# A change to a kernel

A Trainium2 kernel in raw Bass. Each change is traced through the code before it is run; then its result is given, and at the end why.

## The inputs

From the reference program:

~~~python
kernel_name = 'mk_seq_postln_d1_jaxref_r8_17b564'
~~~

The reference program's inputs, by name, type and shape:

~~~text
L0_attn_x: float32 [16, 512, 128]
L0_attn_Wz: float32 [128, 256]
L0_attn_Win: float32 [128, 648]
L0_attn_Wzg: float32 [256, 512]
L0_attn_Wout: float32 [512, 128]
L0_attn_dt_bias: float32 [8]
L0_attn_A_log: float32 [8]
L0_attn_D_param: float32 [8]
L0_ffn_P_w: float32 [64, 128]
L0_ffn_U1: float32 [12, 64]
L0_ffn_U2: float32 [12, 64]
L0_ffn_U3: float32 [12, 64]
L0_ffn_W1: float32 [12, 512, 128]
L0_ffn_W2: float32 [12, 128, 512]
L0_ffn_b2: float32 [12, 128]
~~~

## The kernel

This version passes the check below. Parts that the changes do not touch are left out, as marked.

~~~python
from contextlib import ExitStack
import numpy as np
import concourse.bass as bass
from concourse import mybir
F32 = mybir.dt.float32
F32R = mybir.dt.float32r
I32 = mybir.dt.int32
U32 = mybir.dt.uint32
ALU = mybir.AluOpType
ACT = mybir.ActivationFunctionType
AX = mybir.AxisListType
P = 128
D = 128
NB, T = 16, 512
NC = T // P
H, HD, NS = 8, 64, 64
NQ = H // 2
DI = H * HD
DZ = 2 * D
NK = DZ // P
E, TOPK = 12, 3
HID = 512
NH = HID // P
NG = E * D // T
EG = E // NG
NR = 3
DTROW = 64
DWROW = 32
GROUPS = (1, 2, 2, 2, 2, 2, 2, 2, 1)
GR = len(GROUPS)
FIRST = tuple(sum(GROUPS[:g]) for g in range(GR + 1))
GB = max(GROUPS)
TT = GB * NC
WP = 2 * HID
ROUND = 1.5 * 2.0 ** 23
def tiles_of(g):
    return -(-((TOPK * GROUPS[g] * T + E * (P - 1)) // P) // 4) * 4
TG = max(tiles_of(g) for g in range(GR))
QUADS = [tiles_of(g) // 4 for g in range(GR)]
TILE0 = [sum(tiles_of(k) for k in range(g)) for g in range(GR + 1)]
XGL, HST, HBL, XPS, IDX, DWN, XQ = 2, 2, 2, 2, 3, 6, 2
LOROW = 32
LN_EPS = 1e-5
MIX_USES = (
# ... lines 45 to 57 left out
MIX_USE = {u[0]: n for n, u in enumerate(MIX_USES)}
NX = 3
class Product:
    def __init__(self, sem, name, counts, step=1):
        self.sem, self.name, self.step = sem, name, step
        self.before = [sum(counts[:u]) for u in range(len(counts) + 1)]
        self.done = 0
    def value(self, u, k=None):
        if u < 0:
            return 0
        return (self.before[u + 1] if k is None else self.before[u] + k) * self.step
def layer_program(nc, x, Wz, Win, Wzg, Wout, dt_bias, A_log, D_param, P_w, U1T, U2T, U3T, W1T, W2T, b2, out):
    ctx = ExitStack()
    with ctx:
        at = {}
        def sb(name, shape, dt=F32):
            at[name] = nc.sbuf_base
            return ctx.enter_context(nc.sbuf_tensor(name, shape, dt))
        def over(name, shape, dt, offset):
            return nc.alloc_sbuf_tensor_at(name, shape, dt, offset=offset)
# ... lines 78 to 89 left out
        ident4, upper = sb("ident4", [P, T]), sb("upper", [P, P])
        ident = ident4[:, 0:P]
        strict_r = sb("strict_r", [P, P], F32R)
        pick_f, pick = sb("pick_f", [P, H]), sb("pick", [P, H], F32R)
        rows_s, pairs = sb("rows_s", [P, T], F32R), sb("pairs", [P, DI], F32R)
        iota_i, iota_e = sb("iota_i", [P, TG], I32), sb("iota_e", [P, TG])
        bias_b, neg_a, d_b = sb("bias_b", [P, H]), sb("neg_a", [P, H]), sb("d_b", [P, H])
# ... lines 97 to 100 left out
        CT = sb("CT", [P, T])
# ... lines 102 to 137 left out
        em, wall = sb("em", [P, NC * NR, TOPK]), sb("wall", [P, TOPK, NC * NR])
        ssum, srec = sb("ssum", [P, NC * NR]), sb("srec", [P, NC * NR])
        dwpad = sb("dwpad", [P, NC, DWROW])
        dw2 = sb("dw2", [P, DWN, NC, E])
        M, run, run_new = sb("M", [P, NC, E]), sb("run", [P, E]), sb("run_new", [P, E])
        xbuf = yt[:, :].rearrange("p (c d) -> p c d", c=NC)
        st6, mv, nrm = sb("st6", [P, NC, 6]), sb("mv", [P, NC, 2]), sb("nrm", [P, 6, NC])
        st6o, mvo, nrmo = sb("st6o", [P, NC, 6]), sb("mvo", [P, NC, 2]), sb("nrmo", [P, 6, NC])
        norm_of = {"ln1": (st6, mv, nrm), "ln2": (st6o, mvo, nrmo)}
        rk, ixs = sb("rk", [P, TOPK, TT]), sb("ixs", [P, TOPK, TT], U32)
        wgt, pos_s = sb("wgt", [P, TOPK, TT]), sb("pos_s", [P, TOPK, TT])
        idx = sb("idx", [P, IDX, TOPK, TT], U32)
        cnt_t, cnt_q = sb("cnt_t", [P, E]), sb("cnt_q", [P, 8 + E])
        cum_a, cum_b, base = sb("cum_a", [P, 8 + E]), sb("cum_b", [P, 8 + E]), sb("base", [P, E])
        tab_f, tab = sb("tab_f", [1, TG]), sb("tab", [1, 2, TG], I32)
        arena = sb("arena", [P, 8 * T])
        ring = arena[:, 0:4 * T].rearrange("p (r t) -> p r t", r=4)
        zeros = arena[:, 6 * T:8 * T]
        xgl = [arena[:, i * T:(i + 1) * T].rearrange("p (j d) -> p j d", j=4) for i in range(XGL)]
        hst = [arena[:, (2 + i) * T:(3 + i) * T] for i in range(HST)]
        hbl = [arena[:, (4 + i) * T:(5 + i) * T] for i in range(HBL)]
        acc = [arena[:, (6 + i) * T:(7 + i) * T].rearrange("p (c d) -> p c d", c=NC) for i in range(2)]
        acc_odd = sb("acc_odd", [P, D])
        xps = sb("xps", [P, XPS, TOPK, D])
        xq_hi, xq_lo = sb("xq_hi", [P, XQ, 2 * P], F32R), sb("xq_lo", [P, XQ, 2 * P], F32R)
        gt_hi, gt_lo = sb("gt_hi", [P, T], F32R), sb("gt_lo", [P, T], F32R)
        xs = [nc.dram_tensor(f"xs{i}", (TG * P, D), F32, kind="Internal").ap() for i in range(2)]
        hs = [nc.dram_tensor(f"hs{i}", (TG * P, HID), F32, kind="Internal").ap() for i in range(2)]
        xbs = nc.dram_tensor("xbs", (NB, T, D), F32, kind="Internal").ap()
        xb = [ctx.enter_context(nc.psum_tensor(f"mix_bank{n}", [P, T], F32)) for n in range(NX)]
        turn_bank = ctx.enter_context(nc.psum_tensor("turn_bank", [P, T], F32))
        tp = [turn_bank[:, i * 2 * P:(i + 1) * 2 * P] for i in range(2)]
        hbank = ctx.enter_context(nc.psum_tensor("in_bank", [P, T], F32))
        yb = [ctx.enter_context(nc.psum_tensor(f"out_bank{n}", [P, T], F32)) for n in range(2)]
        rb = ctx.enter_context(nc.psum_tensor("row_bank", [P, T], F32))
        prods = {}
        def product(name, n, step=1):
            prods[name] = Product(ctx.enter_context(nc.semaphore(name)), name, [n] * NB, step)
        def group_product(name, counts, step=1):
            prods[name] = Product(ctx.enter_context(nc.semaphore(name)), name, counts, step)
        for name, n in dict(
            ps_xT=1, xT=1, xT_lo=1, ps_dtB=1, dt_raw=1, dt_v=15, dt_s=2, dt_q=1, a_split=1, ps_BC=1, BC=1,
            ps_z=NK, tanh=NK, silu=NK, silu_hi=NK, silu_lo=NK, ps_X=NC, Xd=NC, ps_zg=NQ, zg=NQ,
            ps_dA=1, dA=1, dA_hi=1, dA_lo=1, ecum=1, cum_hi=1, cum_lo=1, ps_G=1, Gm=1, ps_ends=1, ends=1, Xde=NC - 1,
            ps_st=2, state=NC - 1, st_tmp=NC - 2, ps_decb=NQ, ctd=NQ, ps_seg=H, scan=H, W=H,
            ps_yq=NQ, gated=NQ, ps_out=1, v=1,
            ln1_v=7, ln1_s=2, x1=1, ps_x1T=1, x1T=1, ps_lg=1, lg=1, rt_v=9, rt_m=1, rt_s=1, M=1, dwr=1, wgt=1,
            ps_rank=1, rk_v=1, rk=1, run=1, ps_dwT=1, dwT=1, ps_b2=1, xb=1,
            gelu=NC, ps_tg=NC, g_hi=NC, g_lo=NC, ps_y=NC * NG, comb=NC * (E + 1), ln2_v=7, ln2_s=2, o=1,
        ).items():
            product(name, n)
        product("x_in", 1, 16)
        product("xr", 1, 16)
        pairs_in = [2 * sum(QUADS)]
        tiles = [tiles_of(g) for g in range(GR)]
        for name, counts in dict(
            run_v=[n - 1 for n in GROUPS], ps_cnt=[1] * GR, pos_v=[12] * GR, pos=[1] * GR, tab_v=[3] * GR, tab=[1] * GR,
            scaled=[n * NC * TOPK for n in GROUPS], ps_tx=pairs_in, x_hi=pairs_in, x_lo=pairs_in, ps_h=tiles, h_out=tiles,
        ).items():
            group_product(name, counts)
        sems = {n: ctx.enter_context(nc.semaphore("set_" + n)) for n in
                ("mix_w", "win", "wbdt", "small", "decay_par", "ring0", "ring1", "ring2", "ring3",
                 "w_hi", "w_lo0", "w_lo1", "masks", "cast", "chain", "chain_d", "alog", "ps_r", "router", "pad", "zero_set", "zeroed",
                 "xgl0", "xgl1", "hst0", "hst1", "hbl0", "hbl1", "xps0", "xps1", "accl0", "accl1", "ost0", "ost1", "xst0")}
        waited = {}
        def wait(eng, name, b, k=None):
            p = prods[name]
            v = p.value(b, k)
            seen = waited.setdefault(id(eng), {})
            if v <= 0 or seen.get(name, 0) >= v:
                return
            seen[name] = v
            eng.wait_ge(p.sem, v)
        def landed(eng, name, n, size, each=1):
            if n < 0:
                return
            slot = f"{name}{n % size}"
            v = 16 * each * (n // size + 1)
            seen = waited.setdefault(id(eng), {})
            if seen.get(slot, 0) >= v:
                return
            seen[slot] = v
            eng.wait_ge(sems[slot], v)
        def alone(eng):
            eng.nop(nofuse=True)
        def sig(name, ins):
            p = prods[name]
            p.done += 1
            ins.then_inc(p.sem, p.step)
        def link(eng, name, b, ins, count):
            count[0] += 1
            sig(name, ins)
            wait(eng, name, b, count[0])
        def mm3(ps, pairs, start=True, stop=True, before=lambda j: None):
            last = None
            n = len(pairs)
            for j, (s_hi, s_lo, m_hi, m_lo) in enumerate(pairs):
                before(j)
                nc.tensor.matmul(ps, s_hi, m_hi, start=start and j == 0, stop=False)
                nc.tensor.matmul(ps, s_hi, m_lo, start=False, stop=False)
                last = nc.tensor.matmul(ps, s_lo, m_hi, start=False, stop=stop and j == n - 1)
            return last
        def mix_bank(b, use):
            n = MIX_USE[use]
            if n >= NX:
                before, owner = n - NX, b
            else:
                before, owner = max(m for m in range(len(MIX_USES)) if m % NX == n), b - 1
            _, reader, k = MIX_USES[before]
            wait(nc.tensor, reader, owner, k)
            return xb[n % NX]
        def bank_of(use):
            return xb[MIX_USE[use] % NX]
        tok = lambda c: slice(c * P, (c + 1) * P)
        PE, DVE, AC, PO, SP = nc.tensor, nc.vector, nc.scalar, nc.gpsimd, nc.sync
        NW = 2 * E
        CASTS = 9 + NC
        RING = 4
# ... lines 256 to 258 left out
        def w_tile(k):
            if k < E:
                return W1T[:, k, :], w1v[:, k, 0, :], w1v[:, k, 1, :], ring[:, k % RING, :]
            kc, g = divmod(k - E, NG)
            cols = slice(g * T, (g + 1) * T)
            return W2T[kc * P:(kc + 1) * P, cols], w2_hi[:, kc, cols], w2_lo[:, kc, cols], ring[:, k % RING, :]
        def load_expert_weights(k):
            if k >= RING:
                SP.wait_ge(sems["w_hi"], k - RING + 1)
                SP.wait_ge(sems[f"w_lo{k % 2}"], (k - RING) // 2 + 1)
                SP.wait_ge(sems[f"ring{k % RING}"], 16 * (k // RING))
            SP.dma_start(ring[:, k % RING, :], w_tile(k)[0]).then_inc(sems[f"ring{k % RING}"], 16)
        def setup(eng):
# ... lines 272 to 319 left out
            if eng is DVE:
# ... lines 321 to 327 left out
                for n, parts in enumerate((win_parts, z_parts)):
                    if n == 1:
                        DVE.wait_ge(sems["mix_w"], 32)
                        DVE.tensor_scalar(st_wzg, st_wzg, 0.5, None, ALU.mult).then_inc(sems["chain"], 1)
                        DVE.wait_ge(sems["chain"], 2)
                    for src, hi, _ in parts:
                        last = DVE.tensor_copy(hi, src)
                    last.then_inc(sems["chain"], 1)
                    DVE.wait_ge(sems["chain"], 1 + 2 * n)
                    for src, hi, lo in parts:
                        DVE.tensor_tensor(lo, src, hi.bitcast(F32), ALU.subtract).then_inc(sems["cast"], 1)
                st_x = st_win[:, 2 * NS + H:]
                DVE.wait_ge(sems["decay_par"], 48)
# ... lines 341 to 344 left out
                DVE.wait_ge(sems["chain_d"], 2)
                DVE.tensor_tensor(wxd_lo[:, :], st_x, wxd_hi[:, :].bitcast(F32), ALU.subtract).then_inc(sems["cast"], 1)
                DVE.wait_ge(sems["masks"], 18)
                DVE.tensor_copy(strict_r[:, :], strict).then_inc(sems["cast"], 1)
                DVE.tensor_copy(pick[:, :], pick_f[:, :]).then_inc(sems["cast"], 1)
                DVE.tensor_copy(pairs[:, :], pairs_f).then_inc(sems["cast"], 1)
                DVE.tensor_copy(iota_e[:, :], iota_i[:, :]).then_inc(sems["cast"], 1)
                for c in range(NC):
                    DVE.tensor_copy(rows_s[:, tok(c)], ctd[:, 0, 0:P]).then_inc(sems["cast"], 1)
                DVE.wait_ge(sems["cast"], CASTS)
            if eng is PE:
                PE.wait_ge(sems["masks"], 18)
        def neg_a_ready(eng):
            if eng is AC:
                AC.wait_ge(sems["decay_par"], 48)
                AC.activation(neg_a[:, :], neg_a[:, :], ACT.Exp).then_inc(sems["alog"], 1)
            if eng is DVE:
                DVE.wait_ge(sems["alog"], 1)
                DVE.tensor_scalar(neg_a[:, :], neg_a[:, :], -1.0, None, ALU.mult).then_inc(sems["chain"], 1)
        def router_product(eng):
            if eng is PE:
                PE.wait_ge(sems["small"], 16 * 6)
                PE.wait_ge(sems["pad"], 2)
                PE.matmul(rb[:, 0:NR * E], pw, ut[:, 0:NR * E], start=True, stop=True).then_inc(sems["ps_r"], 1)
            if eng is DVE:
                DVE.wait_ge(sems["ps_r"], 1)
                DVE.tensor_copy(router[:, :], rb[:, 0:NR * E]).then_inc(sems["router"], 1)
        def split_expert_weights(eng, ks):
            for k in ks:
                _, hi, lo, landing = w_tile(k)
                if eng is AC:
                    AC.wait_ge(sems[f"ring{k % RING}"], 16 * (k // RING + 1))
                    AC.copy(hi, landing).then_inc(sems["w_hi"], 1)
                if eng is SP and k + RING < NW:
                    load_expert_weights(k + RING)
                if eng is (PO, DVE)[k % 2]:
                    eng.wait_ge(sems["w_hi"], k + 1)
                    eng.tensor_tensor(lo, landing, hi.bitcast(F32), ALU.subtract).then_inc(sems[f"w_lo{k % 2}"], 1)
        def expert_weights_ready(eng, n):
            eng.wait_ge(sems["w_lo0"], n // 2)
            eng.wait_ge(sems["w_lo1"], n // 2)
            eng.wait_ge(sems["w_hi"], n)
        def mix_x(eng, b):
            if eng is PE:
                wait(PE, "x_in", b)
                ps = mix_bank(b, "xT")
                for c in range(NC):
                    last = PE.transpose(ps[:, tok(c)], x_in[:, c, :], ident[:, :])
                sig("ps_xT", last)
            if eng is AC:
                wait(AC, "ps_xT", b)
                wait(AC, "ps_yq", b - 1)
                wait(AC, "W", b - 1)
                AC.copy(xT_hi[:, :], bank_of("xT")[:, :])
                sig("xT", AC.copy(xT[:, :], bank_of("xT")[:, :]))
            if eng is DVE:
                wait(DVE, "xT", b)
                wait(DVE, "ps_yq", b - 1)
                sig("xT_lo", DVE.tensor_tensor(xT_lo[:, :], xT[:, :], xT_hi[:, :].bitcast(F32), ALU.subtract))
        def mix_dt(eng, b):
            if eng is PE:
# ... lines 406 to 428 left out
                def step(ins):
                    link(PO, "dt_v", b, ins, n)
                    alone(PO)
# ... lines 432 to 467 left out
        def mix_load_next(eng, b):
            if eng is SP:
                wait(SP, "ps_xT", b)
                sig("x_in", SP.dma_start(x_in[:, :, :], x_rows(b + 1)))
        def x_rows(b):
            return x[b].rearrange("(c p) d -> p c d", p=P)
# ... lines 474 to 488 left out
        def mix_silu_split(eng, b):
            for k in range(NK):
                if eng is AC:
                    wait(AC, "silu", b, k + 1)
                    wait(AC, "ps_yq", b - 1)
                    wait(AC, "state", b - 1)
                    sig("silu_hi", AC.copy(silu_hi[:, k, :], silu[:, k, :]))
                if eng is PO:
                    wait(PO, "silu_hi", b, k + 1)
                    sig("silu_lo", PO.tensor_tensor(silu_lo[:, k, :], silu[:, k, :], silu_hi[:, k, :].bitcast(F32),
                                                    ALU.subtract))
# ... lines 500 to 526 left out
        RATES, RATES_LO = slice(0, H), slice(LOROW, LOROW + H)
        CUM, CUM_LO = slice(DTROW, DTROW + H), slice(DTROW + LOROW, DTROW + LOROW + H)
        def inner(rows, sl):
            return rows[sl, :].rearrange("p (c t) -> p c t", c=NC)[:, :, 1:P]
# ... lines 531 to 602 left out
        def mix_states(eng, b):
            N = NQ * HD
            place = (("st01", 0, 1), ("st01", N, 1), ("st2", 0, 2))
            if eng is PE:
                for c, (use, at, _) in enumerate(place):
                    if c != 1:
                        wait(PE, "Xde", b, 2 if c == 0 else 3)
                        ps = mix_bank(b, use)
                    xv = Xde[:, c, :].rearrange("p (q j n) -> p j q n", j=2, n=HD)
# ... lines 612 to 631 left out
        def mix_decay(eng, b, h):
            q, j = divmod(h, 2)
            W = Wt[:, q % 2, j * T:(j + 1) * T]
# ... lines 635 to 649 left out
        def mix_from_start(eng, b, q):
# ... lines 651 to 656 left out
            if eng is DVE:
# ... lines 658 to 660 left out
                if b and place(b)[1] == 0:
                    wait(DVE, "pos", place(b)[0] - 1)
                    wait(DVE, "tab", place(b)[0] - 1)
                wait(DVE, "ps_yq", b if q >= 2 else b - 1, q - 1 if q >= 2 else None)
                sig("ctd", DVE.tensor_tensor(ctd[:, q % 2, :], bank_of(f"decb{q}")[:, 0:cols], CT[:, P:T], ALU.mult))
        def mix_y(eng, b, q):
# ... lines 667 to 704 left out
        def mix_residual(eng, b):
            if eng is SP:
                if b >= GB:
                    wait(SP, "xb", b - GB)
                    g, s = place(b - GB)
                    wait(SP, "scaled", g, TOPK * NC * (s + 1))
                sig("xr", SP.dma_start(x1g[:, b % GB, :, :], x_rows(b)))
# ... lines 712 to 746 left out
        def place(b):
            g = max(k for k in range(GR) if FIRST[k] <= b)
            return g, b - FIRST[g]
        def route_norm(eng, b):
            if eng is DVE:
                wait(DVE, "v", b)
            norm_stats(eng, b, "ln1", x1g[:, b % GB, :, :])
            norm_apply(eng, b, "ln1", x1g[:, b % GB, :, :], x1g[:, b % GB, :, :], "x1", lambda: None)
        def route_transpose(eng, b):
            g, s = place(b)
            if eng is PE:
# ... lines 758 to 761 left out
                for c in range(NC):
                    last = PE.transpose(rb[:, tok(c)], x1g[:, b % GB, c, :], ident[:, :])
                sig("ps_x1T", last)
            if eng is AC:
                wait(AC, "ps_x1T", b)
                landed(AC, "xst", b - 1, 1)
                sig("x1T", AC.copy(x1T, rb[:, :]))
        def route_logits(eng, b):
            g, s = place(b)
            if eng is PE:
                wait(PE, "x1T", b)
                for c in range(NC):
                    last = PE.matmul(rb[:, c * P:c * P + NR * E], x1T[:, tok(c)], router[:, :], start=True, stop=True)
                sig("ps_lg", last)
            if eng is AC:
                wait(AC, "ps_lg", b)
                wait(AC, "ps_yq", b)
                sig("lg", AC.copy(lg[:, :, :].rearrange("p (c r) e -> p c (r e)", c=NC),
                                  rb[:, :].rearrange("p (c n) -> p c n", c=NC)[:, :, 0:NR * E]))
        def route_weights(eng, b):
            g, s = place(b)
            G = NC * NR
            wide3 = [P, G, E]
            mine = slice(s * NC, (s + 1) * NC)
            if eng is DVE:
# ... lines 787 to 789 left out
                for i in range(G):
                    last = DVE.max(mx[:, i, :], lg[:, i, :])
                link(DVE, "rt_v", b, last, n)
                alone(DVE)
                wait(DVE, "rt_s", b - 1)
                sig("rt_m", DVE.tensor_tensor(em[:, :, :], mx[:, :, 0:TOPK], mx[:, :, 0:1].to_broadcast([P, G, TOPK]), ALU.subtract))
                for i in range(G):
                    last = DVE.max_index(ix[:, i, :], mx[:, i, :], lg[:, i, :])
# ... lines 798 to 830 left out
        def route_rank(eng, b):
# ... lines 832 to 846 left out
            if eng is DVE:
# ... lines 848 to 856 left out
                if s == 0:
                    wait(DVE, "ps_cnt", g - 1)
                    sig("run", DVE.tensor_reduce(run[:, :], by_expert, AX.X, ALU.add))
                else:
                    sig("run_v", DVE.tensor_reduce(run_new[:, :], by_expert, AX.X, ALU.add))
                    wait(DVE, "run_v", g, s)
                    wait(DVE, "run", b - 1)
                    sig("run", DVE.tensor_tensor(run[:, :], run[:, :], run_new[:, :], ALU.add))
        def route_rows(eng, b):
            if eng is PE:
                wait(PE, "dwr", b)
                wait(PE, "rk", b)
                alone(PE)
                for c in range(NC):
                    last = PE.transpose(rb[0:DWROW, tok(c)], dwpad[:, c, :], ident[:, :])
                sig("ps_dwT", last)
            if eng is AC:
                wait(AC, "ps_dwT", b)
                sig("dwT", AC.copy(dwT[:, :], rb[0:DWROW, :]))
        def route_b2(eng, b):
            g, s = place(b)
            if eng is PE:
                wait(PE, "dwT", b)
                for c in range(NC):
                    last = PE.matmul(rb[:, tok(c)], dwT[0:E, tok(c)], b2_sb[:, :], start=True, stop=True)
                sig("ps_b2", last)
            if eng is DVE:
# ... lines 884 to 889 left out
        def positions(eng, g):
            b = FIRST[g + 1] - 1
            nt = GROUPS[g] * NC
            if eng is PE:
                wait(PE, "run", b)
                wait(PE, "xb", b)
                sig("ps_cnt", PE.matmul(rb[:, 0:E], upper[:, P - 1:P].to_broadcast([P, P]), run[:, :], start=True, stop=True))
            if eng is DVE:
                n = [0]
                pad = slice(8, 8 + E)
                def back(buf, by):
                    return buf[:, 8 - by:8 - by + E]
                wait(DVE, "ps_cnt", g)
                link(DVE, "pos_v", g, DVE.tensor_scalar(cnt_t[:, :], rb[:, 0:E], 1.0 / P, 0.5 - 0.5 / P, ALU.mult, ALU.add), n)
                link(DVE, "pos_v", g, DVE.tensor_scalar(cnt_t[:, :], cnt_t[:, :], ROUND, None, ALU.add), n)
                link(DVE, "pos_v", g, DVE.tensor_scalar(cnt_q[:, pad], cnt_t[:, :], -ROUND, None, ALU.add), n)
                link(DVE, "pos_v", g, DVE.tensor_tensor(cum_a[:, pad], cnt_q[:, pad], back(cnt_q, 1), ALU.add), n)
                link(DVE, "pos_v", g, DVE.tensor_tensor(cum_b[:, pad], cum_a[:, pad], back(cum_a, 2), ALU.add), n)
                link(DVE, "pos_v", g, DVE.tensor_tensor(cum_a[:, pad], cum_b[:, pad], back(cum_b, 4), ALU.add), n)
                link(DVE, "pos_v", g, DVE.tensor_tensor(cum_b[:, pad], cum_a[:, pad], back(cum_a, 8), ALU.add), n)
                link(DVE, "pos_v", g, DVE.tensor_tensor(base[:, :], cum_b[:, pad], cnt_q[:, pad], ALU.subtract), n)
                link(DVE, "pos_v", g, DVE.tensor_scalar(base[:, :], base[:, :], float(P), -1.0, ALU.mult, ALU.add), n)
                wait(DVE, "rk", b)
                wait(DVE, "wgt", b)
                for k in range(TOPK):
                    last = DVE.tensor_tensor(pos_e[:, k, 0:nt, :], iota_e[:, 0:E].unsqueeze(1).to_broadcast([P, nt, E]),
                                             ixs[:, k, 0:nt].unsqueeze(2).to_broadcast([P, nt, E]), ALU.is_equal)
                link(DVE, "pos_v", g, last, n)
                for k in range(TOPK):
                    last = DVE.tensor_tensor(pos_e[:, k, 0:nt, :], pos_e[:, k, 0:nt, :],
                                             base[:, :].unsqueeze(1).to_broadcast([P, nt, E]), ALU.mult)
                link(DVE, "pos_v", g, last, n)
                link(DVE, "pos_v", g, DVE.tensor_reduce(pos_s[:, :, 0:nt], pos_e[:, :, 0:nt, :], AX.X, ALU.add), n)
                gathered(DVE, g - IDX)
                sig("pos", DVE.tensor_tensor(idx[:, g % IDX, :, 0:nt], pos_s[:, :, 0:nt], rk[:, :, 0:nt], ALU.add))
                m = [0]
                link(DVE, "tab_v", g, DVE.tensor_tensor(tab_e, iota_e[0:1, :].unsqueeze(2).to_broadcast([1, TG, E]),
                                                        cum_b[0:1, pad].unsqueeze(1).to_broadcast([1, TG, E]), ALU.is_ge), m)
                link(DVE, "tab_v", g, DVE.tensor_reduce(tab_f[:, :], tab_e, AX.X, ALU.add), m)
                link(DVE, "tab_v", g, DVE.tensor_scalar(tab_f[:, :], tab_f[:, :], float(E - 1), None, ALU.min), m)
                wait(DVE, "ps_h", g - 2)
                sig("tab", DVE.tensor_scalar(tab[:, g % 2, :], tab_f[:, :], float(WP), None, ALU.mult))
        def gathered(eng, g):
            if g >= 0:
                for n in range(FIRST[g + 1] * NC - HBL, FIRST[g + 1] * NC):
                    landed(eng, "hbl", n, HBL, TOPK)
        def slot_of(g, k, t):
            return bass.IndirectOffsetOnAxis(ap=idx[:, g % IDX, k, t:t + 1], axis=0)
        CLEARS = 2 * -(-TG // 8)
        def clear_slots(eng, n):
            if eng is SP:
                if n == 0:
                    SP.wait_ge(sems["zero_set"], 1)
                to, r0 = xs[n % 2], n // 2 * 8 * P
                r1 = min(r0 + 8 * P, TG * P)
                SP.dma_start(to[r0:r1, :].rearrange("(j p) d -> p j d", p=P),
                             zeros[:, 0:r1 - r0].rearrange("p (j d) -> p j d", d=D)).then_inc(sems["zeroed"], 16)
        def zeroed(eng):
            eng.wait_ge(sems["zeroed"], 16 * CLEARS)
        def scale_x(eng, g, t):
            s = FIRST[g] * NC + t
            if eng is AC:
                if t == 0:
                    wait(AC, "x1", FIRST[g + 1] - 1)
                    wait(AC, "wgt", FIRST[g + 1] - 1)
                landed(AC, "xps", s - XPS, XPS, TOPK)
                for k in range(TOPK):
                    sig("scaled", AC.activation(xps[:, s % XPS, k, :], x1g[:, (FIRST[g] + t // NC) % GB, t % NC, :], ACT.Copy, scale=wgt[:, k, t:t + 1]))
        def scatter_x(eng, g, t):
            s = FIRST[g] * NC + t
            if eng is PO:
                if t == 0:
                    wait(PO, "pos", g)
                    if g == 0:
                        zeroed(PO)
                    if g >= 2:
                        for q in range(QUADS[g - 2] - XGL, QUADS[g - 2]):
                            landed(PO, "xgl", sum(QUADS[:g - 2]) + q, XGL)
                wait(PO, "scaled", g, TOPK * (t + 1))
                for k in range(TOPK):
                    PO.indirect_dma_start(out=xs[g % 2][0:tiles_of(g) * P, :], out_offset=slot_of(g, k, t), in_=xps[:, s % XPS, k, :],
                                          in_offset=None).then_inc(sems[f"xps{s % XPS}"], 16)
        def load_slots(eng, g, q):
            n = sum(QUADS[:g]) + q
            if eng is SP:
                if q == 0:
                    for s in range(FIRST[g + 1] * NC - XPS, FIRST[g + 1] * NC):
                        landed(SP, "xps", s, XPS, TOPK)
                if n >= XGL:
                    landed(SP, "xgl", n - XGL, XGL)
                    wait(SP, "ps_tx", 0, 2 * (n - XGL + 1))
                if n == 0:
                    expert_weights_ready(SP, NW)
                SP.dma_start(xgl[n % XGL], xs[g % 2][q * T:(q + 1) * T, :].rearrange("(j p) d -> p j d", p=P)).then_inc(sems[f"xgl{n % XGL}"], 16)
        def turn_slots(eng, g, p):
            n = 2 * sum(QUADS[:g]) + p
            if eng is PE:
                landed(PE, "xgl", n // 2, XGL)
                wait(PE, "x_lo", 0, n)
                for j in range(2):
                    last = PE.transpose(tp[n % 2][:, tok(j)], xgl[n // 2 % XGL][:, 2 * (n % 2) + j, :], ident[:, :])
                sig("ps_tx", last)
        def split_slots(eng, g, p):
            n = 2 * sum(QUADS[:g]) + p
            hi, lo = xq_hi[:, n % XQ, :], xq_lo[:, n % XQ, :]
            if eng is AC:
                wait(AC, "ps_tx", 0, n + 1)
                if p >= XQ:
                    wait(AC, "ps_h", g, 2 * (p - XQ) + 2)
                else:
                    wait(AC, "ps_h", g - 1, 4 * QUADS[g - 1] + 2 * (p - XQ) + 2 if g else None)
                sig("x_hi", AC.copy(hi, tp[n % 2]))
            if eng is DVE:
                wait(DVE, "x_hi", 0, n + 1)
                sig("x_lo", DVE.tensor_tensor(lo, tp[n % 2], hi.bitcast(F32), ALU.subtract))
        def expert_in(eng, g, j):
            n = 2 * sum(QUADS[:g]) + j // 2
            if eng is PE:
                if j == 0:
                    wait(PE, "tab", g)
                    if g == 0:
                        expert_weights_ready(PE, E)
                at = PE.value_load(tab[0:1, g % 2, j:j + 1], min_val=0, max_val=(E - 1) * WP)
                wait(PE, "x_lo", 0, n + 1)
                wait(PE, "h_out", g - 1 if j == 0 else g, None if j == 0 else j)
                ps, hi, lo = hbank[:, :], xq_hi[:, n % XQ, tok(j % 2)], xq_lo[:, n % XQ, tok(j % 2)]
                PE.matmul(ps, hi, w1[:, bass.ds(at, HID)], start=True, stop=False)
                PE.matmul(ps, hi, w1[:, bass.ds(at + HID, HID)], start=False, stop=False)
                sig("ps_h", PE.matmul(ps, lo, w1[:, bass.ds(at, HID)], start=False, stop=True))
        def evict_in(eng, g, j):
            v = TILE0[g] + j
            if eng is AC:
                wait(AC, "ps_h", g, j + 1)
                if v == 0:
                    expert_weights_ready(AC, NW)
                landed(AC, "hst", v - HST, HST)
                sig("h_out", AC.copy(hst[v % HST], hbank[:, :]))
        def store_in(eng, g, j):
            v = TILE0[g] + j
            if eng is SP:
                if j == 0:
                    gathered(SP, g - 2)
                wait(SP, "h_out", g, j + 1)
                SP.dma_start(hs[g % 2][j * P:(j + 1) * P, :], hst[v % HST]).then_inc(sems[f"hst{v % HST}"], 16)
        def gather_h(eng, g, t, k):
            n = FIRST[g] * NC + t
            if eng is PO:
                if t == 0 and k == 0:
                    for v in range(TILE0[g + 1] - HST, TILE0[g + 1]):
                        landed(PO, "hst", v, HST)
                if k == 0:
                    if n >= HBL:
                        wait(PO, "ps_tg", (n - HBL) // NC, (n - HBL) % NC + 1)
                else:
                    PO.wait_ge(sems[f"hbl{n % HBL}"], 16 * (TOPK * (n // HBL) + k))
                PO.indirect_dma_start(out=hbl[n % HBL], out_offset=None, in_=hs[g % 2][0:tiles_of(g) * P, :], in_offset=slot_of(g, k, t),
                                      compute_op=ALU.add if k else ALU.bypass).then_inc(sems[f"hbl{n % HBL}"], 16)
        def expert_gelu(eng, g, t):
            n = FIRST[g] * NC + t
            if eng is AC:
                landed(AC, "hbl", n, HBL, TOPK)
                sig("gelu", AC.activation(hbl[n % HBL], hbl[n % HBL], ACT.Gelu))
        def combined(eng, n, m):
            if n >= 0:
                wait(eng, "comb", n // NC, n % NC * (E + 1) + (m + 1) * EG)
        def turn_hidden(eng, g, t):
            n = FIRST[g] * NC + t
            if eng is PE:
                wait(PE, "gelu", n // NC, n % NC + 1)
                combined(PE, n - 1, 1)
                for k in range(NH):
                    last = PE.transpose(yb[0][:, tok(k)], hbl[n % HBL][:, tok(k)], ident[:, :])
                sig("ps_tg", last)
        def split_hidden(eng, g, t):
            n = FIRST[g] * NC + t
            b, c = divmod(n, NC)
            if eng is AC:
                wait(AC, "ps_tg", b, c + 1)
                if n:
                    wait(AC, "ps_y", (n - 1) // NC, ((n - 1) % NC + 1) * NG)
                sig("g_hi", AC.copy(gt_hi[:, :], yb[0][:, :]))
            if eng is DVE:
                wait(DVE, "g_hi", b, c + 1)
                sig("g_lo", DVE.tensor_tensor(gt_lo[:, :], yb[0][:, :], gt_hi[:, :].bitcast(F32), ALU.subtract))
        def load_acc(eng, b):
            if eng is SP:
                if b == 0:
                    zeroed(SP)
                landed(SP, "ost", b - 2, 2)
                landed(SP, "xst", b, 1)
                SP.dma_start(acc[b % 2], xbs[b].rearrange("(c p) d -> p c d", p=P)).then_inc(sems[f"accl{b % 2}"], 16)
        def expert_out(eng, g, i):
            t, m = divmod(i, NG)
            n = FIRST[g] * NC + t
            b, c = divmod(n, NC)
            w = slice(m * T, (m + 1) * T)
            if eng is PE:
                wait(PE, "g_lo", b, c + 1)
                if n == 0 and m == 0:
                    expert_weights_ready(PE, NW)
                if m != 1:
                    combined(PE, *((n - 1, 2) if m == 0 else (n, 0)))
                sig("ps_y", mm3(yb[(m + 1) % 2][:, :], [(gt_hi[:, tok(k)], gt_lo[:, tok(k)], w2_hi[:, k, w], w2_lo[:, k, w])
                                                        for k in range(NH)]))
        def combine(eng, g, i):
            t, m = divmod(i, NG)
            n = FIRST[g] * NC + t
            b, c = divmod(n, NC)
            per = E + 1
            if eng is DVE:
                if c == 0 and m == 0:
                    landed(DVE, "accl", b, 2)
                wait(DVE, "ps_y", b, c * NG + m + 1)
                for s in range(EG):
                    e = m * EG + s
                    k = c * per + e
                    ps, wt, dst = yb[(m + 1) % 2][:, s * D:(s + 1) * D], dw2[:, b % DWN, c, e:e + 1], (acc[b % 2][:, c, :], acc_odd[:, :])[e % 2]
                    if e >= 2:
                        wait(DVE, "comb", b, k - 1)
                    if e == 1:
                        sig("comb", DVE.tensor_scalar(dst, ps, wt, None, ALU.mult))
                    else:
                        sig("comb", DVE.scalar_tensor_tensor(dst, ps, wt, dst, ALU.mult, ALU.add))
                if m == NG - 1:
                    wait(DVE, "comb", b, (c + 1) * per - 1)
                    sig("comb", DVE.tensor_tensor(acc[b % 2][:, c, :], acc[b % 2][:, c, :], acc_odd[:, :], ALU.add))
                    wait(DVE, "comb", b, (c + 1) * per)
                    if c == NC - 1:
                        norm_stats(DVE, b, "ln2", acc[b % 2])
        def finish_root(eng, b):
            if eng is AC:
                norm_stats(AC, b, "ln2", acc[b % 2])
        def finish(eng, b):
            norm_apply(eng, b, "ln2", acc[b % 2], acc[b % 2], "o", lambda: None)
            if eng is SP:
                wait(SP, "o", b)
                SP.dma_start(out[b].rearrange("(c p) d -> p c d", p=P), acc[b % 2]).then_inc(sems[f"ost{b % 2}"], 16)
        HOOKS = 21
        END = NB * HOOKS
        SCATTERS, FILL = 0.5, 6
        MIXED, ALONE, TILE, JOB = 2.5, 3.7, 0.9, 2.75
        def plan():
            at_hook = {}
            def put(now, what, *args):
                at_hook.setdefault(now, {}).setdefault(what, []).append(args)
            scattered = []
            for g in range(GR):
                start = FIRST[g + 1] * HOOKS
                for t in range(GROUPS[g] * NC):
                    now = start + int(t / SCATTERS)
                    put(now, "scale", g, t)
                    put(now + 1, "scatter", g, t)
                scattered.append(now + 1)
            tiles = [(g, j) for g in range(GR) for j in range(4 * QUADS[g])]
            jobs = [(n, m) for n in range(NB * NC) for m in range(NG)]
            group = [g for g in range(GR) for _ in range(GROUPS[g] * NC)]
            start_in, ready, turn, done = [0] * GR, [None] * GR, {}, {}
            start_in[0] = scattered[0] + 4
            now, credit, nt, nj = 0, 0.0, 0, 0
            while nj < len(jobs):
                credit = min(credit + (MIXED if now < END else ALONE), 2 * JOB)
                some = 0
                while some < 2 and nt < len(tiles) and credit > 0:
                    g, j = tiles[nt]
                    if now < start_in[g]:
                        break
                    n = jobs[nj][0]
                    if some and n in turn and turn[n] < now:
                        break
                    if j == 0:
                        put(now - 3, "first_load", g)
                        put(now - 1, "first_turn", g)
                    put(now, "tile", g, j)
                    credit, some, nt = credit - TILE, some + 1, nt + 1
                    if j == 4 * QUADS[g] - 1:
                        ready[g] = now + FILL
                        if g + 1 < GR:
                            start_in[g + 1] = max(scattered[g + 1] + 4, now + 1)
                        break
                n, m = jobs[nj]
                if n not in turn and ready[group[n]] is not None:
                    turn[n] = max(ready[group[n]], done.get(n - 1, 0))
                if n in turn and now > turn[n] and credit > 0:
                    put(now, "job", group[n], (n - FIRST[group[n]] * NC) * NG + m)
                    credit, nj = credit - JOB, nj + 1
                    if m == NG - 1:
                        done[n] = now
                now += 1
            finished = []
            for n in range(NB * NC):
                g, b, c = group[n], n // NC, n % NC
                t = n - FIRST[g] * NC
                for k in range(TOPK):
                    put(turn[n] - 5 + k, "gather", g, t, k)
                put(turn[n] - 1, "gelu", g, t)
                put(turn[n], "turn", g, t)
                if c == 0:
                    put(max(turn[n] - 9, finished[b - 2] + 1 if b >= 2 else 0), "acc", b)
                if c == NC - 1:
                    put(done[n] + 2, "root", b)
                    put(done[n] + 4, "finish", b)
                    finished.append(done[n] + 4)
            for k in range(NW):
                put(k // 2, "weights", k)
            for n in range(CLEARS):
                put(8 + n, "clear", n)
            return at_hook
        PLAN = plan()
        LAST = max(PLAN)
        def share(eng, now):
            todo = PLAN.get(now, {})
            for g, in todo.get("first_load", ()):
                for q in range(XGL):
                    load_slots(eng, g, q)
            for g, j in todo.get("tile", ()):
                expert_in(eng, g, j)
                evict_in(eng, g, j)
                p, r = divmod(j, 2)
                if r == 0 and p + 1 < 2 * QUADS[g]:
                    turn_slots(eng, g, p + 1)
                    split_slots(eng, g, p + 1)
                    if p % 2 == 0 and p // 2 + XGL < QUADS[g]:
                        load_slots(eng, g, p // 2 + XGL)
                store_in(eng, g, j)
            for g, in todo.get("first_turn", ()):
                turn_slots(eng, g, 0)
                split_slots(eng, g, 0)
            for b, in todo.get("acc", ()):
                load_acc(eng, b)
            for g, t in todo.get("gelu", ()):
                expert_gelu(eng, g, t)
            for b, in todo.get("finish", ()):
                finish(eng, b)
            for b, in todo.get("root", ()):
                finish_root(eng, b)
            for g, i in todo.get("job", ()):
                expert_out(eng, g, i)
                combine(eng, g, i)
            for g, t in todo.get("turn", ()):
                turn_hidden(eng, g, t)
                split_hidden(eng, g, t)
            for g, t, k in todo.get("gather", ()):
                gather_h(eng, g, t, k)
            for g, t in todo.get("scatter", ()):
                scatter_x(eng, g, t)
            for g, t in todo.get("scale", ()):
                scale_x(eng, g, t)
            for k, in todo.get("weights", ()):
                split_expert_weights(eng, [k])
            for n, in todo.get("clear", ()):
                clear_slots(eng, n)
        def front_x(eng, b):
            mix_x(eng, b)
            if b + 1 < NB:
                mix_load_next(eng, b)
# ... lines 1245 to 1247 left out
            def tick():
                share(eng, hook[0])
                hook[0] += 1
# ... lines 1251 to 1324 left out
        def program(eng):
            waited[id(eng)] = {}
            setup(eng)
            first_front(eng, 0)
            for b in range(NB):
                body(eng, b)
            for now in range(END, LAST + 1):
                share(eng, now)
            if eng is SP:
                for b in range(NB - 2, NB):
                    landed(SP, "ost", b, 2)
        block = ctx.enter_context(nc.Block())
        @block.sync
        def _(eng):
            program(SP)
        @block.tensor
        def _(eng):
            program(PE)
        @block.vector
        def _(eng):
            program(DVE)
        @block.scalar
        def _(eng):
            program(AC)
        @block.gpsimd
        def _(eng):
            program(PO)
        for p in prods.values():
            assert p.done == p.before[-1] - (p.name == "x_in"), (p.name, p.done, p.before[-1])
def kernel(L0_attn_x, L0_attn_Wz, L0_attn_Win, L0_attn_Wzg, L0_attn_Wout, L0_attn_dt_bias, L0_attn_A_log,
# ... lines 1355 to 1368 left out
    aps = [nc.dram_tensor("in_" + k, v.shape, mybir.dt.from_np(v.dtype), kind="ExternalInput").ap() for k, v in arrays.items()]
    res = nc.dram_tensor("result", (NB, T, D), F32, kind="ExternalOutput").ap()
# ... lines 1371 to 1374 left out
~~~

## The check

Each version is built for the chip and then run in the instruction-level simulator with its race detector on. The run must end, and the outputs must be finite and agree with the reference within bounds. A version can fail by a data race, a semaphore race, a deadlock, NaN or inf, wrong values, a read of memory that it has not written, or a refusal by the build. The simulator fills memory that was never written with NaN and refuses most reads of bytes that still belong to an earlier tile.

## Change 1, to the kernel above

~~~diff
--- before.py
+++ after.py
@@ -165,9 +165,7 @@
         hs = [nc.dram_tensor(f"hs{i}", (TG * P, HID), F32, kind="Internal").ap() for i in range(2)]
         xbs = nc.dram_tensor("xbs", (NB, T, D), F32, kind="Internal").ap()
         xb = [ctx.enter_context(nc.psum_tensor(f"mix_bank{n}", [P, T], F32)) for n in range(NX)]
-        turn_bank = ctx.enter_context(nc.psum_tensor("turn_bank", [P, T], F32))
-        tp = [turn_bank[:, i * 2 * P:(i + 1) * 2 * P] for i in range(2)]
-        hbank = ctx.enter_context(nc.psum_tensor("in_bank", [P, T], F32))
+        sb_bank = [ctx.enter_context(nc.psum_tensor(f"in_bank{n}", [P, T], F32)) for n in range(2)]
         yb = [ctx.enter_context(nc.psum_tensor(f"out_bank{n}", [P, T], F32)) for n in range(2)]
         rb = ctx.enter_context(nc.psum_tensor("row_bank", [P, T], F32))
         prods = {}
@@ -986,24 +984,22 @@
             if eng is PE:
                 landed(PE, "xgl", n // 2, XGL)
                 wait(PE, "x_lo", 0, n)
+                wait(PE, "h_out", 0, 2 * n - 1)
                 for j in range(2):
-                    last = PE.transpose(tp[n % 2][:, tok(j)], xgl[n // 2 % XGL][:, 2 * (n % 2) + j, :], ident[:, :])
+                    last = PE.transpose(sb_bank[3 * n % 2][:, tok(j)], xgl[n // 2 % XGL][:, 2 * (n % 2) + j, :], ident[:, :])
                 sig("ps_tx", last)
         def split_slots(eng, g, p):
             n = 2 * sum(QUADS[:g]) + p
-            hi, lo = xq_hi[:, n % XQ, :], xq_lo[:, n % XQ, :]
+            hi, lo, ps = xq_hi[:, n % XQ, :], xq_lo[:, n % XQ, :], sb_bank[3 * n % 2][:, 0:2 * P]
             if eng is AC:
                 wait(AC, "ps_tx", 0, n + 1)
-                if p >= XQ:
-                    wait(AC, "ps_h", g, 2 * (p - XQ) + 2)
-                else:
-                    wait(AC, "ps_h", g - 1, 4 * QUADS[g - 1] + 2 * (p - XQ) + 2 if g else None)
-                sig("x_hi", AC.copy(hi, tp[n % 2]))
+                wait(AC, "ps_h", 0, 2 * (n - XQ) + 2)
+                sig("x_hi", AC.copy(hi, ps))
             if eng is DVE:
                 wait(DVE, "x_hi", 0, n + 1)
-                sig("x_lo", DVE.tensor_tensor(lo, tp[n % 2], hi.bitcast(F32), ALU.subtract))
+                sig("x_lo", DVE.tensor_tensor(lo, ps, hi.bitcast(F32), ALU.subtract))
         def expert_in(eng, g, j):
-            n = 2 * sum(QUADS[:g]) + j // 2
+            n, s = 2 * sum(QUADS[:g]) + j // 2, j % 2
             if eng is PE:
                 if j == 0:
                     wait(PE, "tab", g)
@@ -1011,8 +1007,9 @@
                         expert_weights_ready(PE, E)
                 at = PE.value_load(tab[0:1, g % 2, j:j + 1], min_val=0, max_val=(E - 1) * WP)
                 wait(PE, "x_lo", 0, n + 1)
-                wait(PE, "h_out", g - 1 if j == 0 else g, None if j == 0 else j)
-                ps, hi, lo = hbank[:, :], xq_hi[:, n % XQ, tok(j % 2)], xq_lo[:, n % XQ, tok(j % 2)]
+                if s == 0:
+                    wait(PE, "h_out", 0, 2 * n)
+                ps, hi, lo = sb_bank[(3 * n + 1 + s) % 2][:, :], xq_hi[:, n % XQ, tok(s)], xq_lo[:, n % XQ, tok(s)]
                 PE.matmul(ps, hi, w1[:, bass.ds(at, HID)], start=True, stop=False)
                 PE.matmul(ps, hi, w1[:, bass.ds(at + HID, HID)], start=False, stop=False)
                 sig("ps_h", PE.matmul(ps, lo, w1[:, bass.ds(at, HID)], start=False, stop=True))
@@ -1023,7 +1020,7 @@
                 if v == 0:
                     expert_weights_ready(AC, NW)
                 landed(AC, "hst", v - HST, HST)
-                sig("h_out", AC.copy(hst[v % HST], hbank[:, :]))
+                sig("h_out", AC.copy(hst[v % HST], sb_bank[(3 * (v // 2) + 1 + v % 2) % 2][:, :]))
         def store_in(eng, g, j):
             v = TILE0[g] + j
             if eng is SP:
@@ -1127,7 +1124,7 @@
         HOOKS = 21
         END = NB * HOOKS
         SCATTERS, FILL = 0.5, 6
-        MIXED, ALONE, TILE, JOB = 2.5, 3.7, 0.9, 2.75
+        MIXED, ALONE, PAIR, JOB = 2.5, 3.7, 1.8, 2.75
         def plan():
             at_hook = {}
             def put(now, what, *args):
@@ -1140,7 +1137,7 @@
                     put(now, "scale", g, t)
                     put(now + 1, "scatter", g, t)
                 scattered.append(now + 1)
-            tiles = [(g, j) for g in range(GR) for j in range(4 * QUADS[g])]
+            pairs = [(g, p) for g in range(GR) for p in range(2 * QUADS[g])]
             jobs = [(n, m) for n in range(NB * NC) for m in range(NG)]
             group = [g for g in range(GR) for _ in range(GROUPS[g] * NC)]
             start_in, ready, turn, done = [0] * GR, [None] * GR, {}, {}
@@ -1148,24 +1145,17 @@
             now, credit, nt, nj = 0, 0.0, 0, 0
             while nj < len(jobs):
                 credit = min(credit + (MIXED if now < END else ALONE), 2 * JOB)
-                some = 0
-                while some < 2 and nt < len(tiles) and credit > 0:
-                    g, j = tiles[nt]
-                    if now < start_in[g]:
-                        break
-                    n = jobs[nj][0]
-                    if some and n in turn and turn[n] < now:
-                        break
-                    if j == 0:
+                if nt < len(pairs) and credit > 0 and now >= start_in[pairs[nt][0]]:
+                    g, k = pairs[nt]
+                    if k == 0:
                         put(now - 3, "first_load", g)
                         put(now - 1, "first_turn", g)
-                    put(now, "tile", g, j)
-                    credit, some, nt = credit - TILE, some + 1, nt + 1
-                    if j == 4 * QUADS[g] - 1:
+                    put(now, "pair", g, k)
+                    credit, nt = credit - PAIR, nt + 1
+                    if k == 2 * QUADS[g] - 1:
                         ready[g] = now + FILL
                         if g + 1 < GR:
-                            start_in[g + 1] = max(scattered[g + 1] + 4, now + 1)
-                        break
+                            start_in[g + 1] = max(scattered[g + 1] + 4, now + 4)
                 n, m = jobs[nj]
                 if n not in turn and ready[group[n]] is not None:
                     turn[n] = max(ready[group[n]], done.get(n - 1, 0))
@@ -1201,16 +1191,17 @@
             for g, in todo.get("first_load", ()):
                 for q in range(XGL):
                     load_slots(eng, g, q)
-            for g, j in todo.get("tile", ()):
-                expert_in(eng, g, j)
-                evict_in(eng, g, j)
-                p, r = divmod(j, 2)
-                if r == 0 and p + 1 < 2 * QUADS[g]:
-                    turn_slots(eng, g, p + 1)
-                    split_slots(eng, g, p + 1)
-                    if p % 2 == 0 and p // 2 + XGL < QUADS[g]:
-                        load_slots(eng, g, p // 2 + XGL)
-                store_in(eng, g, j)
+            for g, k in todo.get("pair", ()):
+                for j in (2 * k, 2 * k + 1):
+                    expert_in(eng, g, j)
+                    evict_in(eng, g, j)
+                if k + 1 < 2 * QUADS[g]:
+                    turn_slots(eng, g, k + 1)
+                    split_slots(eng, g, k + 1)
+                    if k % 2 == 0 and k // 2 + XGL < QUADS[g]:
+                        load_slots(eng, g, k // 2 + XGL)
+                for j in (2 * k, 2 * k + 1):
+                    store_in(eng, g, j)
             for g, in todo.get("first_turn", ()):
                 turn_slots(eng, g, 0)
                 split_slots(eng, g, 0)
~~~

### Trace

1. Hunks in order.
 - PSUM: `turn_bank` with its two halves `tp`, and `hbank`, become `sb_bank[0..1]`, [P, T] F32 each.
 - `turn_slots`: adds `wait(PE, "h_out", 0, 2 * n - 1)` and writes `sb_bank[3 * n % 2]`.
 - `split_slots`: reads that bank; the `ps_h` wait is now counted globally.
 - `expert_in`: `h_out` wait only for s == 0, value 2n; output goes to `sb_bank[(3 * n + 1 + s) % 2]`.
 - `evict_in`: reads `sb_bank[(3 * (v // 2) + 1 + v % 2) % 2]`.
 - Constants and `plan`: TILE 0.9 becomes PAIR 1.8, a pair per hook, next group from `now + 4`.
 - `share`: two tiles, next turn and split, load, then two stores.

2. PSUM space. Before: 3 mix + turn + in + 2 out + row = 8. After: 3 + 2 + 2 + 1 = 8. A [P, 512] F32 tensor is 2 KiB per partition, one bank, so the total fits exactly.

3. Do the global counts mean what they say? `Product.value(0, k)` is `before[0] + k` = k. `h_out` and `ps_h` have counts `tiles`, one increment per tile across groups, so k is a global tile count. `TILE0` is a sum of multiples of 4, so v // 2 equals n = 2·sum(QUADS) + j // 2. For n = 0, the values -1, 0 and -2 are skipped by `v <= 0`. The totals stay 4·QUADS[g] per group, so the final `p.done` assertion is unaffected.

4. Bank rotation by hand.
 - n=0: turn bank 0, tile 0 bank 1, tile 1 bank 0.
 - n=1: turn bank 1, tile 2 bank 0, tile 3 bank 1.
 - n=2: turn bank 0, tile 4 bank 1, tile 5 bank 0.
 The evict formula gives v=0: 1, v=1: 2%2=0, v=2: 4%2=0, v=3: 5%2=1, v=4: 7%2=1. These agree with the writers.

5. Can a turn overwrite an unread tile? Turn n=1 writes bank 1, last used by tile 0; it waits `h_out` ≥ 1, which is tile 0's copy. A middle case: turn n=10 uses bank 0, whose previous slot is 28, tile 18; the wait is 19, which includes tile 18. In general slot 3n-2 is tile 2n-2, count 2n-1. Closed by the added wait.

6. Can the first tile overwrite the second of the pair before? Tile 2 (slot 4, bank 0) follows tile 1 (slot 2); `wait(PE, "h_out", 0, 2)` covers it. For n=10, tile 20 waits 20, which includes tile 19.

7. The second tile has no `h_out` wait. Slot 3n+2 was last used as slot 3n, the turn of the same pair. Its readers are AC (`x_hi`) and DVE (`x_lo`), and DVE waited `x_hi` first. PE waits `x_lo` ≥ n+1 before either tile. The earlier tile of that bank was already cleared by the turn's wait, so this is ordered too.

8. Bank collisions, which the Trainium skill's PSUM page says occur whenever two engines share a bank and quadrant at once, even read against read. While AC evicts tile 2n from slot 3n+1, PE writes slot 3n+2, the other bank. While AC evicts tile 2n+1 from slot 3n+2, PE turns into slot 3n+3, again the other bank. AC and DVE both read a turn bank, but DVE waits `x_hi`. Accumulation: each tile's three matmuls are adjacent on PE, the first with start=True, and no turn enters between them, so no group's bits are cleared midway.

9. The split buffers. Split n overwrites `xq_hi[:, n % 2]`, last read by pair n-2, tiles up to 2n-3. The wait is 2(n-2)+2 = 2n-2 completions, exact. At a group edge the same global count holds. `xq_lo` is written by DVE after `x_hi`, so it inherits that order.

10. Deadlock within a pair? PE: tiles 2n, 2n+1, turn n+1. AC: evict both, split n+1. Turn n+1 needs evict 2n, whose `landed("hst", v-2)` needs the store of 2n-2, issued by SP in the previous pair. Evict 2n+1 needs the store of 2n-1, likewise previous. SP's load with k even, q = k/2+2, needs `ps_tx` for turn k+1, issued by PE just before and independent of this pair's stores. SP then stores both tiles after `h_out`. No cycle.

11. Group edges. With the last pair at hook h, the next group starts at h+4 or later, its first loads at h+1 or later and first turn at h+3 or later. The q=1 load needs all earlier turns, already in program order. The loads come at `scattered + 1` or later, after the scatter hook. PE, AC and DVE thus turn before the first tile. Gathers begin at `turn - 5` ≥ h+1, after the last store's hook; `landed(PO, "hst", v, HST)` in `gather_h` closes the store-before-gather order.

12. Does the new pace make a long-range wait circular? `store_in` at j=0 waits for gathers of g-2. A two-batch group has 36 tiles, 18 pairs, 32.4 credit, and 24 jobs, 66 credit; 98.4 against 42·2.5 = 105 per period. Starting at credit 5.5 after income: pair, job, 0.95; then -1.1; then 1.4-1.8=-0.4; then 2.1-1.8-2.75=-2.45; then -1.75, and so on. Pairs go almost every hook, jobs about every fourth while pairs run. Tiles of g run about +19 to +37 after the group's end, ready about +43. Jobs then fill +43 to about +83. Tiles of g+2 begin at +103, so the gathers of g precede them. `dw2` reuse after six batches and `idx` reuse after three groups (+126) also have room. These are estimates, but tiles finish no later than under the old two-tile limit.

13. `hbl` reuse: gather at turn[n]-5 waits turn[n-2]. Three jobs, one per hook, separate successive turns by at least 3, so turn[n-2] ≤ turn[n]-6. Fine.

14. Names. `pairs` inside `plan` is local and does not disturb the SBUF tensor. `tp`, `hbank` and TILE have no remaining use in printed lines; left-out parts such as `setup` cannot be checked. `sb_bank` operands are PSUM reads on AC and DVE with one PSUM tensor input each, legal.

15. Weighing: no fault found. The riskiest access is the second tile of a pair writing the bank that held its own turn, closed by `wait(PE, "x_lo", 0, n + 1)`. The residual risk is the replanned hook timing. The forecast is a pass.

Verdict before the run: it passes the check (chance of passing: 88 in 100).

### Result

The version passed the check.

## Why change 1 passed

A near version deadlocked:

~~~text
DeadlockException: Deadlock detected!
simulate(): machine quiescent with 20 timeline(s) still parked — deadlock:
  core 0 I-1101: parked on SemWait { wait: SyncWait { sync_type: semaphore, id: 183, ant_name: Some("ps_tx"), wait_mode: sem_ge_imm, wait_value: Some(138), wait_reg: None }, receive_overhead_ns: 0 }
  core 0 I-14291: parked on SemWait { wait: SyncWait { sync_type: semaphore, id: 187, ant_name: Some("h_out"), wait_mode: sem_ge_imm, wait_value: Some(273), wait_reg: None }, receive_overhead_ns: 29 }
[cut]
~~~

From that version to this one:

~~~diff
--- before.py
+++ after.py
@@ -1156,5 +1156,5 @@
                         ready[g] = now + FILL
                         if g + 1 < GR:
-                            start_in[g + 1] = max(scattered[g + 1] + 4, now + 1)
+                            start_in[g + 1] = max(scattered[g + 1] + 4, now + 4)
                 n, m = jobs[nj]
                 if n not in turn and ready[group[n]] is not None:
~~~

The easiest place to break is a group's edge, held by `start_in[g + 1] = max(scattered[g + 1] + 4, now + 4)`. Let the last pair stand at hook h. `put(now - 3, "first_load", g)` then falls at h+1 or later, after every turn and store of the old group on each queue.

With `now + 1` it can fall at h-2, and `share` runs `first_load` before that hook's pair. Groups 0 to 7 hold 6 + 7·9 = 69 quads. The second load of the last group waits for `ps_tx` 2·69 = 138, which is the first parked wait. The turn that brings it is n = 137, and its new `wait(PE, "h_out", 0, 2 * n - 1)` asks for 273, the second parked wait. Count 273 is the copy of tile 272. That copy needs `landed(AC, "hst", v - HST, HST)`, the store of tile 270. With pairs on consecutive hooks, that store is queued on SP behind the blocked load. The printed waits do not name the queues; this chain follows from the code.

The passing kernel kept `now + 1` safely. Its turn had no `h_out` wait. At two tiles per hook, its preceding tile 272 needed only tile 271's copy, hence the store of 269, already queued. The deciding rule is the code's queue order.

On a chip. No chip run of this version is shown, and a pass in the simulator leaves that open.

The trace in hindsight. The forecast was right. Step 11 decided it: first loads at h+1 or later, with the second load's turns "already in program order". It did not follow the new `h_out` wait on to `hst` and SP's stores, so the danger behind `now + 4` was never named. Step 10 traced that same chain, correctly, but only inside a group. Step 15 called the tile written over its own turn's bank the riskiest access, while the near run broke at the group edge. Step 12's "tiles finish no later than under the old two-tile limit" is an estimate that leaves out the start moving from `now + 1` to `now + 4`. The pass settles its doubt about long waits for this plan, and step 14's about left-out uses of the removed names.

To carry over. When a change makes a producer wait for a later stage's output, recheck every load that the plan hoists across a group edge: where the stores that this stage needs are issued by the same engine as the load that waits for the producer, as on SP here, they must be queued before it.
